# A change to a kernel

A Trainium2 kernel in Tile for eight cores. Each change is traced through the code before it is run; then its result is given, and at the end why.

## The inputs

From the reference program:

~~~python
kernel_name = 'mk_adaln_d1_jaxref_r8_43ea11'
~~~

The reference program's inputs, by name, type and shape, before any split over the cores:

~~~text
L0_attn_x: bfloat16 [4, 512, 256]
L0_attn_wq: bfloat16 [256, 256]
L0_attn_wk: bfloat16 [256, 64]
L0_attn_wv: bfloat16 [256, 64]
L0_attn_wo: bfloat16 [256, 256]
L0_ffn_gate_w: bfloat16 [16, 256]
L0_ffn_expert_up_w: bfloat16 [16, 352, 256]
L0_ffn_expert_down_w: bfloat16 [16, 256, 176]
L0_ffn_shared_up_w: bfloat16 [704, 256]
L0_ffn_shared_down_w: bfloat16 [256, 352]
L0_c: bfloat16 [4, 256]
L0_wmod: bfloat16 [256, 1536]
~~~

## The kernel

This version passes the check below.

~~~python
import contextlib
import math
import ml_dtypes
import numpy as np
import concourse.bass as bass
from concourse import mybir
from concourse.kernels.custom_comms.operand import get_peer_info
from concourse.libnrt import PhysicalAddress, logical_to_physical_core_id
ACT = mybir.ActivationFunctionType
ALU = mybir.AluOpType
AX = mybir.AxisListType
BF = mybir.dt.bfloat16
F32 = mybir.dt.float32
REPEAT = 2
GROUPS = [list(range(8))]
def input_shard_spec():
    return {
        "L0_attn_x": (("core_a", "core_b"), None, None),
        "L0_c": (("core_a", "core_b"), None),
    }
def _tables():
    f = np.arange(64)[None, :]
    p = np.arange(128)[:, None]
    masks = np.stack([2 * f + j >= p for j in range(2)]).astype(np.float32)
    ident = np.eye(128, dtype=np.float32)
    ones8 = np.zeros((128, 4, 32), np.float32)
    for i in range(4):
        ones8[:, i, 8 * i : 8 * i + 8] = 1
    key = np.arange(256)[None, :]
    caps = np.stack([np.where(key <= 2 * p + j, 3.3e38, -3.3e38) for j in range(2)]).astype(np.float32)
    b = ml_dtypes.bfloat16
    return masks.astype(b), ident.astype(b), ones8.reshape(128, 128).astype(b), caps.astype(b)
def kernel(tc, ins, outs):
    nc = tc.nc
    out = outs[0]
    x, c = ins["L0_attn_x"], ins["L0_c"]
    wq, wk, wv, wo = (ins["L0_attn_" + n] for n in ("wq", "wk", "wv", "wo"))
    gate_w, eu, ed = ins["L0_ffn_gate_w"], ins["L0_ffn_expert_up_w"], ins["L0_ffn_expert_down_w"]
    su, sd, wmod = ins["L0_ffn_shared_up_w"], ins["L0_ffn_shared_down_w"], ins["L0_wmod"]
    np_mask, np_id, np_ones8, np_cap = _tables()
    d_mask, d_id = nc.inline_tensor(np_mask, name="t_mask"), nc.inline_tensor(np_id, name="t_id")
    d_ones8 = nc.inline_tensor(np_ones8, name="t_ones")
    d_cap = nc.inline_tensor(np_cap, name="t_cap")
    with (
        tc.sbuf_pool(name="w", bufs=1) as w,
        tc.sbuf_pool(name="st", bufs=4) as st,
        tc.sbuf_pool(name="pp", bufs=8) as pp,
        tc.tile_pool(name="dp", bufs=1, space=bass.MemoryType.DRAM) as dp,
        tc.psum_pool(name="ps", bufs=3) as ps,
        tc.psum_pool(name="pm", bufs=2) as pm,
        contextlib.ExitStack() as es,
    ):
        ET = mybir.EngineType
        es.enter_context(tc.manual_schedule(engines={ET.PE, ET.Activation, ET.DVE, ET.Pool, ET.SP}))
        def S():
            return ps.tile([128, 2, 512], F32, name="s")
        def M(dt=F32):
            return pm.tile([128, 512 if dt == F32 else 1024], dt, name="m")
        xa = w.tile([128, 4, 256], BF, name="xa")
        xv = x[0].rearrange("(k p) d -> p k d", p=128)
        cT = w.tile([128, 2], BF, name="cT")
        wm = w.tile([128, 2, 1536], BF, name="wm")
        wmv = wmod[:, :].rearrange("(k p) n -> p k n", p=128)
        ident = w.tile([128, 128], BF, name="ident")
        ones8 = w.tile([128, 4, 32], BF, name="ones8")
        wqs = w.tile([128, 2, 288], BF, name="wqs")
        nc.vector.memzero(wqs[:, :, 256:288])
        wks = w.tile([128, 2, 64], BF, name="wks")
        wkp = w.tile([128, 2, 8, 32], BF, name="wkp")
        wvs = w.tile([128, 2, 64], BF, name="wvs")
        wos = w.tile([128, 2, 256], BF, name="wos")
        mask = w.tile([128, 64], BF, name="mask")
        cap = w.tile([128, 256], BF, name="cap")
        xo = w.tile([128, 2, 256], BF, name="xo")
        wdn = w.tile([128, 2, 16, 48], BF, name="wdn")
        sdn = w.tile([128, 2, 352], BF, name="sdn")
        gwT = w.tile([128, 2, 16], BF, name="gwT")
        suT = w.tile([128, 2, 704], BF, name="suT")
        euT = w.tile([128, 2, 5632], BF, name="euT")
        edT = w.tile([128, 1, 4096], BF, name="edT")
        nc.sync.dma_start(out=xa[:, 0:2], in_=xv[:, 0:2])
        nc.scalar.dma_start(out=cT[:], in_=c[0].rearrange("(k p) -> p k", p=128))
        nc.gpsimd.dma_start(out=ident[:], in_=d_id[:, :])
        nc.gpsimd.dma_start(out=ones8[:].rearrange("p a b -> p (a b)"), in_=d_ones8[:, :])
        nc.sync.dma_start(out=xa[:, 2:4], in_=xv[:, 2:4])
        nc.scalar.dma_start(out=wm[:, :, 0:512], in_=wmv[:, :, 0:512])
        nc.sync.dma_start(out=wks[:], in_=wk[:, :].rearrange("(k p) n -> p k n", p=128))
        nc.sync.dma_start(out=wqs[:, :, 0:256], in_=wq[:, :].rearrange("(k p) n -> p k n", p=128))
        nc.sync.dma_start(out=wvs[:], in_=wv[:, :].rearrange("(k p) n -> p k n", p=128))
        j = nc.sync.partition_id() % 2
        jpe = nc.tensor.partition_id() % 2
        nc.sync.dma_start(out=mask[:], in_=d_mask[bass.ds(j, 1)].squeeze(0))
        nc.sync.dma_start(out=xo[:], in_=x[0].rearrange("(t p two) d -> two p t d", two=2, p=128)[bass.ds(j, 1)].squeeze(0))
        nc.sync.dma_start(out=wm[:, :, 512:1536], in_=wmv[:, :, 512:1536])
        nc.sync.dma_start(out=wos[:], in_=wo[:, :].rearrange("(k p) n -> p k n", p=128))
        nc.sync.dma_start(out=sdn[:], in_=sd[:, :].rearrange("(k p) n -> p k n", p=128))
        for k in range(2):
            nc.sync.dma_start(out=wdn[:, k], in_=ed[:, k * 128 : (k + 1) * 128, 128:176].rearrange("e p i -> p e i"))
        nc.sync.dma_start(out=cap[:], in_=d_cap[bass.ds(j, 1)].squeeze(0))
        nc.sync.dma_start_transpose(out=gwT[:], in_=gate_w[:, :])
        nc.sync.dma_start_transpose(out=suT[:], in_=su[:, :])
        nc.sync.dma_start_transpose(out=euT[:], in_=eu[:, :, :].flatten_outer_dims())
        nc.sync.dma_start_transpose(out=edT[:], in_=ed[:, :, :].flatten_outer_dims()[:, 0:128])
        warm = w.tile([128, 512], BF, name="warm")
        nc.vector.memzero(warm[:])
        dum = w.tile([128, 2], F32, name="dum")
        nc.scalar.activation(dum[:], warm[:, 0:2], ACT.Exp)
        nc.vector.memzero(wkp[:])
        ebase = w.tile([128, 16], F32, name="ebase")
        mhalf = w.tile([128, 4], F32, name="mhalf")
        onec = w.tile([128, 1], BF, name="onec")
        nc.gpsimd.memset(onec[:], 1.0)
        gs = w.tile([128, 2, 8], F32, name="gs")
        cwb = w.tile([128, 2, 128], BF, name="cwb")
        nc.gpsimd.memset(mhalf[:], -0.5)
        nc.gpsimd.memset(ebase[:], math.e)
        nc.gpsimd.memset(gs[:], -1e30)
        nc.gpsimd.memset(cwb[:], 0.0)
        vpad = w.tile([128, 4, 8, 160], BF, name="vpad")
        nc.vector.memzero(vpad[:, 0:2].rearrange("p k g c -> p (k g c)").bitcast(F32))
        nc.gpsimd.memset(vpad[:, 2:4].rearrange("p k g c -> p (k g c)").bitcast(F32), 0.0)
        pw = M()
        def dummies(n):
            for _ in range(n):
                nc.tensor.matmul(pw[:], lhsT=warm[:, 0:128], rhs=warm[:], start=True, stop=True)
        dummies(14)
        sc = w.tile([128, 2], F32, name="sc")
        nc.scalar.activation(sc[:], cT[:], ACT.Exp, scale=-1.0)
        nc.vector.tensor_scalar_add(sc[:], sc[:], 1.0)
        nc.vector.reciprocal(sc[:], sc[:])
        scb = w.tile([128, 2, 128], BF, name="scb")
        scv = w.tile([128, 2], BF, name="scv")
        nc.vector.tensor_mul(scv[:], sc[:], cT[:])
        mods = w.tile([128, 8], F32, name="mods")
        def mod_mm(m0):
            p = M()
            for a in range(2):
                for dc in range(2):
                    for k in range(2):
                        o = (m0 + a) * 256 + dc * 128
                        nc.tensor.matmul(
                            p[:, 2 * a + dc : 2 * a + dc + 1], lhsT=wm[:, k, o : o + 128], rhs=scv[:, k : k + 1],
                            start=(k == 0), stop=(k == 1),
                        )
            return p
        def mod_evac(dst, p):
            nc.vector.tensor_copy(dst[:, 0:2], p[:, 0:2])
            nc.vector.tensor_scalar_add(dst[:, 2:4], p[:, 2:4], 1.0)
        def ln_stats(src, n):
            stt = st.tile([128, n, 6], F32, name="lnst")
            agg = st.tile([128, n, 2], F32, name="lnag")
            for b in range(n):
                nc.vector.bn_stats(out=stt[:, b], in_=src[:, b])
            for b in range(n):
                nc.vector.bn_aggr(out=agg[:, b], in_=stt[:, b])
            rs = st.tile([128, n], F32, name="lnrs")
            nc.vector.tensor_scalar_add(rs[:], agg[:, :, 1], 1e-5)
            nc.gpsimd.tensor_tensor(rs[:], rs[:], mhalf[:, 0:n], op=ALU.pow)
            return agg, rs
        def ln_norm(dst, src, n, agg, rs):
            for b in range(n):
                nc.vector.tensor_scalar(
                    dst[:, b], src[:, b], agg[:, b, 0:1], rs[:, b : b + 1], op0=ALU.subtract, op1=ALU.mult
                )
        xn = w.tile([128, 4, 256], BF, name="xn")
        hT = w.tile([128, 2, 256, 2], BF, name="hT")
        hflat = hT[:].rearrange("p c f two -> p c (f two)")
        QT = w.tile([128, 2, 2, 4, 128], BF, name="QT")
        KT = w.tile([128, 2, 512], BF, name="KT")
        def h_transpose(hf):
            if hf == 0:
                pt = ps.tile([128, 2, 1024], BF, name="s")
            else:
                pt = M(BF)[:].rearrange("p (c n) -> p c n", c=2)
            for dc in range(2):
                for kb in range(2):
                    nc.tensor.transpose(
                        pt[:, dc, kb * 128 : (kb + 1) * 128],
                        xn[:, 2 * hf + kb, dc * 128 : (dc + 1) * 128], ident[:],
                    )
            return pt
        def h_evac(hf, pt, dc, eng):
            o, i = hflat[:, dc, hf * 256 : (hf + 1) * 256], pt[:, dc, 0:256]
            if eng == "v":
                nc.vector.tensor_scalar(o, i, mods[:, 2 + dc : 3 + dc], mods[:, dc : dc + 1], op0=ALU.mult, op1=ALU.add)
            else:
                nc.scalar.activation(o, i, ACT.Identity, scale=mods[:, 2 + dc : 3 + dc], bias=mods[:, dc : dc + 1])
        def qk_mm(hf, t):
            p = S()
            for k in range(2):
                nc.tensor.matmul(
                    p[0:128, 1, 0:256], lhsT=wkp[:, k, 4 * t : 4 * t + 4].rearrange("p g d -> p (g d)")[:, 0:128],
                    rhs=hflat[:, k, hf * 256 : (hf + 1) * 256], start=(k == 0), stop=(k == 1),
                )
            for i in range(4):
                o = t * 128 + i * 8
                for k in range(2):
                    nc.tensor.matmul(
                        p[0:128, 0, i * 128 : (i + 1) * 128], lhsT=wqs[:, k, o : o + 128],
                        rhs=hT[:, k, hf * 128 : (hf + 1) * 128, bass.ds(jpe, 1)].squeeze(2),
                        start=(k == 0), stop=(k == 1),
                    )
            return p
        def kB_mm():
            p = M()
            for t in range(2):
                for k in range(2):
                    nc.tensor.matmul(
                        p[0:128, t * 256 : (t + 1) * 256],
                        lhsT=wkp[:, k, 4 * t : 4 * t + 4].rearrange("p g d -> p (g d)")[:, 0:128],
                        rhs=hflat[:, k, 256:512], start=(k == 0), stop=(k == 1),
                    )
            return lambda: nc.vector.tensor_copy(KT[0:128, :, 256:512], p[0:128].rearrange("p (t n) -> p t n", t=2))
        def qB_mm(t):
            p = M()
            for i in range(4):
                o = t * 128 + i * 8
                for k in range(2):
                    nc.tensor.matmul(
                        p[0:128, i * 128 : (i + 1) * 128], lhsT=wqs[:, k, o : o + 128],
                        rhs=hT[:, k, 128:256, bass.ds(jpe, 1)].squeeze(2), start=(k == 0), stop=(k == 1),
                    )
            return lambda: nc.vector.tensor_copy(QT[0:128, 1, t].rearrange("p i q -> p (i q)"), p[0:128])
        def k_evac(hf, t, p):
            nc.vector.tensor_copy(KT[0:128, t, hf * 256 : (hf + 1) * 256], p[0:128, 1, 0:256])
        def q_evac(hf, t, p, eng):
            f = nc.vector.tensor_copy if eng == "v" else nc.scalar.copy
            f(QT[0:128, hf, t].rearrange("p i q -> p (i q)"), p[0:128, 0])
        def v_mm(hf):
            pv = M()
            for kb in range(2):
                for k in range(2):
                    nc.tensor.matmul(
                        pv[:, kb * 64 : (kb + 1) * 64],
                        lhsT=hflat[:, k, (2 * hf + kb) * 128 : (2 * hf + kb + 1) * 128], rhs=wvs[:, k],
                        start=(k == 0), stop=(k == 1),
                    )
            return pv
        def v_evac(hf, pv):
            vc = st.tile([128, 16, 8], BF, name="vc")
            nc.vector.tensor_copy(vc[:].rearrange("p a d -> p (a d)"), pv[:, 0:128])
            nc.gpsimd.tensor_copy(
                vpad[:, 2 * hf : 2 * hf + 2].rearrange("p k g (i c) -> p (k g) i c", c=40)[:, :, :, 0:8],
                vc[:].unsqueeze(2).broadcast_to((128, 16, 4, 8)),
            )
        scale = 1.0 / math.sqrt(8)
        yT = w.tile([128, 2, 2, 128], BF, name="yT")
        def scores(hf, t, kb, mid, pre):
            nq = 64 if kb == 2 * hf + 1 else 128
            ss = []
            for rp in range(2):
                s = S()
                ss.append(s)
            for _ in range(REPEAT):
                for r in range(4):
                    nc.tensor.matmul(
                        ss[r // 2][:, r % 2, 0 : 4 * nq], lhsT=KT[32 * r : 32 * r + 32, t, kb * 128 : (kb + 1) * 128],
                        rhs=QT[32 * r : 32 * r + 32, hf, t, :, 128 - nq : 128], start=True, stop=True,
                    )
            if pre is not None:
                pre()
            res = []
            for rp in range(2):
                P = pp.tile([128, 2, 512], BF, name="P")
                nc.scalar.activation(P[:, :, 0 : 4 * nq], ss[rp][:, :, 0 : 4 * nq], ACT.Exp, scale=scale)
                if kb >= 2 * hf:
                    pd = P[:, :, 0 : 4 * nq].rearrange("p c (h q) -> p c h q", q=nq)[:, :, :, 0:64]
                    nc.vector.tensor_tensor(
                        pd, pd, mask[:].unsqueeze(1).unsqueeze(1).broadcast_to((128, 2, 4, 64)), op=ALU.mult
                    )
                res.append(P)
                if rp == 0 and mid is not None:
                    mid()
            return res
        def pv(hf, t, kb, Ps, nd, first, last):
            nq = 64 if kb == 2 * hf + 1 else 128
            for i in range(4):
                for a in range(2):
                    for r in range(4):
                        lhsT = vpad[:, kb, 4 * t + r, 32 * i : 32 * i + 32] if a == 0 else ones8[:, i]
                        nc.tensor.matmul(
                            nd[32 * r : 32 * r + 32, a * 256 + 128 - nq : a * 256 + 128], lhsT=lhsT,
                            rhs=Ps[r // 2][:, r % 2, i * nq : (i + 1) * nq],
                            start=(first and i == 0 and a == 0), stop=(last and i == 3),
                            tile_position=(0, 32 * r), skip_group_check=True,
                        )
        stray = w.tile([128, 4, 128], BF, name="stray")
        safe = w.tile([1, 2], mybir.dt.int32, name="safe")
        def check_range(hf):
            pk = M()
            for t in range(2):
                nc.tensor.matmul(pk[0:1, 0:128], lhsT=onec[:], rhs=stray[:, 2 * hf + t], start=(t == 0), stop=(t == 1))
            cnt = st.tile([1, 1], F32, name="cnt")
            nc.vector.tensor_reduce(cnt[:], pk[0:1, 0:128], axis=AX.X, op=ALU.add)
            nc.vector.tensor_scalar(safe[:, hf : hf + 1], cnt[:], 0.0, None, op0=ALU.is_equal)
        def load_ok(hf):
            return nc.values_load(
                safe[:, hf : hf + 1], min_val=0, max_val=1,
                skip_runtime_bounds_check_because="a comparison result, 0 or 1",
            )
        yrow = w.tile([128, 2, 128], BF, name="yrow")
        def safe_attention(hf, ok, more=None):
            nk = 256 * (hf + 1)
            with tc.If(ok < 1, preferred_fallthrough_block=True):
                b0 = M()
                b1 = M() if hf else b0
                sc0 = b0[:, 0:nk]
                pt = b1[:, 256 : 256 + nk // 2].bitcast(BF)
                py = b1[:, 240:248] if hf else b0[:, 400:408]
                with tc.For_i(0, 4) as i:
                    qi = st.tile([128, 2, 128], BF, name="f_q")
                    nc.vector.tensor_copy(qi[:], QT[:, hf, :, bass.ds(i, 1)].squeeze(2))
                    for t in range(2):
                        for r in range(4):
                            nc.tensor.matmul(
                                sc0, lhsT=qi[32 * r : 32 * r + 32, t],
                                rhs=KT[32 * r : 32 * r + 32, t, 0:nk], start=True, stop=True,
                            )
                            sm = st.tile([128, 512], F32, name="f_s")
                            nc.vector.tensor_tensor(sm[:, nk - 256 : nk], sc0[:, nk - 256 : nk], cap[:], op=ALU.min)
                            if hf:
                                nc.vector.tensor_copy(sm[:, 0:256], sc0[:, 0:256])
                            mx = st.tile([128, 1], F32, name="f_m")
                            nc.vector.tensor_reduce(mx[:], sm[:, 0:nk], axis=AX.X, op=ALU.max)
                            nc.vector.tensor_scalar(sm[:, 0:nk], sm[:, 0:nk], mx[:], scale, op0=ALU.subtract, op1=ALU.mult)
                            pr = st.tile([128, 512], BF, name="f_p")
                            nc.gpsimd.tensor_tensor(
                                pr[:, 0:nk], ebase[:, 0:1].broadcast_to((128, nk)), sm[:, 0:nk], op=ALU.pow
                            )
                            dn = st.tile([128, 1], F32, name="f_d")
                            nc.vector.tensor_reduce(dn[:], pr[:, 0:nk], axis=AX.X, op=ALU.add)
                            nc.vector.reciprocal(dn[:], dn[:])
                            for kb in range(nk // 128):
                                nc.tensor.transpose(
                                    pt[:, kb * 128 : (kb + 1) * 128], pr[:, kb * 128 : (kb + 1) * 128], ident[:]
                                )
                            pT = st.tile([128, 512], BF, name="f_pt")
                            nc.vector.tensor_copy(pT[:, 0:nk], pt[:, 0:nk])
                            for kb in range(nk // 128):
                                nc.tensor.matmul(
                                    py, lhsT=pT[:, kb * 128 : (kb + 1) * 128], rhs=vpad[:, kb, 4 * t + r, 0:8],
                                    start=(kb == 0), stop=(kb == nk // 128 - 1),
                                )
                            nc.vector.tensor_scalar(
                                yrow[:, t, bass.ds(32 * r + 8 * i, 8)], py, dn[:], None, op0=ALU.mult
                            )
                for t in range(2):
                    nc.tensor.transpose(pt[:, t * 128 : (t + 1) * 128], yrow[:, t], ident[:])
                nc.vector.tensor_copy(yT[:, :, hf], pt[:, 0:256].rearrange("p (t n) -> p t n", t=2))
                if more is not None:
                    more()
        def normalize(hf, t, nd):
            rec = st.tile([128, 128], F32, name="rec")
            nc.vector.reciprocal(rec[:], nd[:, 256:384])
            nc.vector.tensor_mul(yT[:, t, hf], nd[:, 0:128], rec[:])
            clip = st.tile([128, 128], F32, name="clip")
            nc.gpsimd.tensor_scalar(clip[:], rec[:], 1e-25, 1e20, op0=ALU.max, op1=ALU.min)
            nc.gpsimd.tensor_tensor(stray[:, 2 * hf + t], clip[:], rec[:], op=ALU.subtract)
        steps = []
        for hf in range(2):
            for t in range(2):
                kbs = [0, 1] if hf == 0 else [2, 3, 0, 1]
                for n, kb in enumerate(kbs):
                    steps.append((hf, t, kb, n == 0, n == len(kbs) - 1))
        state = {"pend": [], "nd": None}
        def flush_pv(keep):
            while len(state["pend"]) > keep:
                hf, t, kb, first, last, Ps = state["pend"].pop(0)
                if first:
                    state["nd"] = M()
                pv(hf, t, kb, Ps, state["nd"], first, last)
                if last:
                    normalize(hf, t, state["nd"])
        def att_step(n, mid=None, pre=None, lag=2):
            hf, t, kb, first, last = steps[n]
            state["pend"].append((hf, t, kb, first, last, scores(hf, t, kb, mid, pre)))
            flush_pv(lag)
        mods2 = w.tile([128, 4], F32, name="mods2")
        grow = w.tile([128, 2, 256], F32, name="grow")
        wdT = w.tile([128, 9, 256], BF, name="wdT")
        gtl = w.tile([128, 2, 16, 48], BF, name="gtl")
        utl = w.tile([128, 2, 16, 48], BF, name="utl")
        sel = w.tile([128, 22 * 128], BF, name="sel")
        def prep_mods():
            mod_evac(mods2, mod_mm(3))
        def prep_row(a):
            m = (2, 5)[a]
            pg = M()
            for k in range(2):
                nc.tensor.matmul(
                    pg[:, 0:256], lhsT=scb[:, k], rhs=wm[:, k, m * 256 : (m + 1) * 256], start=(k == 0), stop=(k == 1)
                )
            g = st.tile([128, 256], F32, name="gfl")
            gsg = st.tile([128, 256], F32, name="gsg")
            gab = st.tile([128, 256], F32, name="gab")
            nc.vector.tensor_copy(g[:], pg[:, 0:256])
            yield
            nc.vector.tensor_scalar(gsg[:], g[:], 0.0, 2.0, op0=ALU.is_ge, op1=ALU.mult)
            nc.vector.scalar_tensor_tensor(gab[:], g[:], -1.0, g[:], op0=ALU.mult, op1=ALU.max)
            nc.vector.tensor_scalar_max(gab[:], gab[:], 0.25)
            nc.vector.scalar_tensor_tensor(grow[:, a], gsg[:], 1.0, gab[:], op0=ALU.subtract, op1=ALU.mult)
        def prep_down(c0, eng=None):
            wf = wdn[:].rearrange("p k e i -> p k (e i)")
            n = min(4, 9 - c0)
            pw = M(BF)[:].rearrange("p (c n) -> p c n", n=256)
            for cc in range(c0, c0 + n):
                m = 96 if cc == 8 else 128
                for k in range(2):
                    srcw = wf[:, k, cc * 128 : (cc + 1) * 128] if cc < 6 else sdn[:, k, (cc - 6) * 128 : (cc - 6) * 128 + m]
                    nc.tensor.transpose(pw[0:m, cc - c0, k * 128 : (k + 1) * 128], srcw, ident[:])
            m = 96 if c0 == 8 else 128
            copy = nc.scalar.copy if eng is None else eng.tensor_copy
            return lambda: copy(wdT[0:m, c0 : c0 + n], pw[0:m, 0:n])
        def prep_pool():
            nc.gpsimd.tensor_copy(
                sel[:, 0:2048].rearrange("p (e n) -> p e n", n=128), ident[:, 0:16].unsqueeze(2).broadcast_to((128, 16, 128))
            )
            nc.gpsimd.tensor_copy(
                sel[:, 2048:2816].rearrange("p (e n) -> p e n", n=48), ident[:, 0:16].unsqueeze(2).broadcast_to((128, 16, 48))
            )
        def prep_tails():
            euv = euT[:].rearrange("p k (e i) -> p k e i", e=16)
            for k in range(2):
                nc.gpsimd.tensor_copy(gtl[:, k], euv[:, k, :, 128:176])
                nc.gpsimd.tensor_copy(utl[:, k], euv[:, k, :, 304:352])
        gtf, utf = gtl[:].rearrange("p k e i -> p k (e i)"), utl[:].rearrange("p k e i -> p k (e i)")
        x2 = w.tile([128, 2, 256], F32, name="x2")
        xn2 = w.tile([128, 2, 256], BF, name="xn2")
        h2T = w.tile([128, 2, 2, 128], BF, name="h2T")
        cwT = w.tile([128, 2, 128], BF, name="cwT")
        cwB = w.tile([128, 2, 22, 128], BF, name="cwB")
        cwD = [dp.tile([16, 128], BF, name=f"cwD{q}") for q in range(2)]
        def spread_main(q):
            nc.sync.dma_start(out=cwD[q][:], in_=cwT[0:16, q])
            nc.sync.dma_start(
                out=cwB[:, q, 0:16].rearrange("p a b -> p (a b)"),
                in_=cwD[q][:].rearrange("a b -> (a b)").unsqueeze(0).broadcast_to((128, 2048)),
            )
        def post(q):
            po = M()
            for t in range(2):
                nc.tensor.matmul(po[:, 0:256], lhsT=yT[:, t, q], rhs=wos[:, t], start=(t == 0), stop=(t == 1))
            yield
            nc.vector.tensor_mul(x2[:, q], po[:, 0:256], grow[:, 0])
            yield
            nc.vector.tensor_add(x2[:, q], x2[:, q], xo[:, q])
            yield
            stt = st.tile([128, 6], F32, name="lnst2")
            agg = st.tile([128, 2], F32, name="lnag2")
            rs = st.tile([128, 1], F32, name="lnrs2")
            nc.vector.bn_stats(out=stt[:], in_=x2[:, q])
            yield
            nc.vector.bn_aggr(out=agg[:], in_=stt[:])
            yield
            nc.vector.tensor_scalar_add(rs[:], agg[:, 1:2], 1e-5)
            nc.gpsimd.tensor_tensor(rs[:], rs[:], mhalf[:, 0:1], op=ALU.pow)
            yield
            nc.vector.tensor_scalar(xn2[:, q], x2[:, q], agg[:, 0:1], rs[:], op0=ALU.subtract, op1=ALU.mult)
            yield
            pt = M(BF)
            for dc in range(2):
                nc.tensor.transpose(pt[:, dc * 128 : (dc + 1) * 128], xn2[:, q, dc * 128 : (dc + 1) * 128], ident[:])
            yield
            for dc in range(2):
                nc.vector.tensor_scalar(
                    h2T[:, q, dc], pt[:, dc * 128 : (dc + 1) * 128], mods2[:, 2 + dc : 3 + dc], mods2[:, dc : dc + 1],
                    op0=ALU.mult, op1=ALU.add,
                )
            yield
        def gate_a(q):
            pl = M()
            for dc in range(2):
                nc.tensor.matmul(pl[:, 0:16], lhsT=h2T[:, q, dc], rhs=gwT[:, dc], start=(dc == 0), stop=(dc == 1))
            return pl
        def gate_x(q, pl):
            lg = pl[:, 0:16]
            mx = st.tile([128, 1], F32, name="mx")
            nc.vector.tensor_reduce(mx[:], lg, axis=AX.X, op=ALU.max)
            lm = st.tile([128, 16], F32, name="lm")
            nc.vector.tensor_scalar(lm[:], lg, mx[:], None, op0=ALU.subtract)
            ex = st.tile([128, 16], F32, name="ex")
            nc.gpsimd.tensor_tensor(ex[:], ebase[:], lm[:], op=ALU.pow)
            return lm, ex
        def gate_b(q, lm, ex):
            nc.vector.tensor_reduce(gs[:, q, 0:4], lm[:].rearrange("p (g e) -> p g e", g=4), axis=AX.X, op=ALU.max)
            yield
            m8 = st.tile([128, 8], F32, name="m8")
            gr = st.tile([128, 8], F32, name="gr")
            nc.vector.max(m8[:], gs[:, q])
            nc.vector.memset(m8[:, 2:8], 1.0)
            yield
            nc.vector.match_replace(gr[:], m8[:], gs[:, q], 2.0)
            yield
            nc.vector.tensor_scalar(gr[:, 0:4], gr[:, 0:4], 2.0, -1e30, op0=ALU.not_equal, op1=ALU.mult)
            yield
            msk = st.tile([128, 16], F32, name="msk")
            nc.vector.tensor_tensor(
                msk[:].rearrange("p (g e) -> p g e", g=4), gr[:, 0:4].unsqueeze(2).broadcast_to((128, 4, 4)),
                lm[:].rearrange("p (g e) -> p g e", g=4), op=ALU.add,
            )
            yield
            e8 = st.tile([128, 8], F32, name="e8")
            er = st.tile([128, 16], F32, name="er")
            nc.vector.max(e8[:], msk[:])
            nc.vector.memset(e8[:, 4:8], 1.0)
            yield
            nc.vector.match_replace(er[:], e8[:], msk[:], 2.0)
            yield
            sm = st.tile([128, 1], F32, name="sm")
            nc.vector.tensor_reduce(sm[:], ex[:], axis=AX.X, op=ALU.add)
            cw = st.tile([128, 16], F32, name="cw")
            ws = st.tile([128, 1], F32, name="ws")
            nc.vector.scalar_tensor_tensor(cw[:], er[:], 2.0, ex[:], op0=ALU.is_equal, op1=ALU.mult)
            yield
            nc.vector.tensor_reduce(ws[:], cw[:], axis=AX.X, op=ALU.add)
            yield
            nc.vector.scalar_tensor_tensor(ws[:], sm[:], 1e-20, ws[:], op0=ALU.mult, op1=ALU.add)
            yield
            nc.vector.reciprocal(ws[:], ws[:])
            yield
            nc.vector.tensor_scalar(cwb[:, q, 0:16], cw[:], ws[:], None, op0=ALU.mult)
            yield
        def gate_c(q):
            pc = M(BF)
            nc.tensor.transpose(pc[:, 0:128], cwb[:, q], ident[:])
            return lambda: nc.vector.tensor_copy(cwT[:, q], pc[:, 0:128])
        def spread(q, c0, vec=False):
            n = min(8, 22 - c0)
            pb = S()
            for cc in range(n):
                o = (c0 + cc) * 128
                nc.tensor.matmul(
                    pb[:, cc // 4, (cc % 4) * 128 : (cc % 4 + 1) * 128], lhsT=sel[:, o : o + 128], rhs=cwT[:, q],
                    start=True, stop=True,
                )
            (nc.vector.tensor_copy if vec else nc.scalar.copy)(
                cwB[:, q, c0 : c0 + n].rearrange("p a b -> p (a b)"), pb[:].rearrange("p a b -> p (a b)")[:, 0 : n * 128]
            )
        shared = [(suT, cc * 128, suT, 352 + cc * 128, wdT[: 96 if cc == 2 else 128, 6 + cc], None) for cc in range(3)]
        main = [(euT, e * 352, euT, e * 352 + 176, edT[:, 0, e * 256 : (e + 1) * 256], e) for e in range(16)]
        tail = [(gtf, cc * 128, utf, cc * 128, wdT[:, cc], 16 + cc) for cc in range(6)]
        order = [shared[2]] + shared[0:2] + main + tail
        groups = [order[0:1]] + [order[a : a + 4] for a in range(1, 25, 4)]
        mine = w.tile([128, 2, 256], BF, name="mine")
        avs, late = {}, {}
        def up(q, n, via_act=False):
            g = groups[n]
            m = 96 if len(g) == 1 else 128
            gu = S()
            for b, ch in enumerate(g):
                for a in range(2):
                    for k in range(2):
                        src, o = ch[2 * a], ch[2 * a + 1]
                        po = a * 256 + (b % 2) * 128
                        nc.tensor.matmul(
                            gu[0:m, b // 2, po : po + 128], lhsT=src[:, k, o : o + m], rhs=h2T[:, q, k],
                            start=(k == 0), stop=(k == 1),
                        )
            sg = pp.tile([128, 4, 128], BF, name="sg")
            if (q, n) not in avs:
                avs[q, n] = pp.tile([128, 4, 128], BF, name="av", bufs=14)
            av = avs[q, n]
            nb = len(g)
            hb = (nb + 1) // 2
            wd = min(nb, 2) * 128
            sgv = sg[:].rearrange("p (h b) t -> p h (b t)", h=2)
            avv = av[:].rearrange("p (h b) t -> p h (b t)", h=2)
            nc.scalar.activation(sgv[0:m, 0:hb, 0:wd], gu[0:m, 0:hb, 0:wd], ACT.Silu)
            uv = gu[0:m, 0:hb, 256 : 256 + wd]
            if via_act:
                ub = pp.tile([128, 4, 128], BF, name="ub")
                uv = ub[:].rearrange("p (h b) t -> p h (b t)", h=2)[0:m, 0:hb, 0:wd]
                nc.scalar.copy(uv, gu[0:m, 0:hb, 256 : 256 + wd])
            late[q, n] = lambda: nc.vector.tensor_mul(avv[0:m, 0:hb, 0:wd], sgv[0:m, 0:hb, 0:wd], uv)
        def gated(q, n):
            late[q, n]()
        def weigh(q, n, eng):
            g, av = groups[n], avs[q, n]
            rt = [b for b in range(len(g)) if g[b][5] is not None]
            if rt:
                b0, c0 = rt[0], g[rt[0]][5]
                eng.tensor_tensor(
                    av[:, b0 : len(g)], av[:, b0 : len(g)], cwB[:, q, c0 : c0 + len(rt)], op=ALU.mult
                )
        accs = {}
        def down(q, n, stop=False):
            if q not in accs:
                accs[q] = M()
            g = groups[n]
            m = 96 if len(g) == 1 else 128
            for b, ch in enumerate(g):
                nc.tensor.matmul(
                    accs[q][:, 0:256], lhsT=avs[q, n][0:m, b], rhs=ch[4][0:m],
                    start=(n == 0 and b == 0), stop=(stop and b == 3),
                )
        def finish(q):
            yq = st.tile([128, 256], F32, name="yq")
            nc.vector.tensor_mul(yq[:], accs[q][:, 0:256], grow[:, 1])
            nc.vector.tensor_add(mine[:, q], yq[:], x2[:, q])
        got = [w.tile([128, 8, 256], BF, name=f"got{q}") for q in range(2)]
        def collect(q):
            ov = out[:, :, :].rearrange("b (t p two) d -> t p b two d", two=2, t=2)[q]
            recv = cc.sems[q]
            for arm in tc.SwitchCoreId([mybir.EngineType.Pool], n=128):
                rank = arm.logical % 8
                cores = [
                    PhysicalAddress.from_phys(
                        logical_to_physical_core_id(arm.logical - rank + r, arm.node_id_4), node_id=arm.node_id_4
                    )
                    for r in range(8)
                ]
                if rank:
                    peer = get_peer_info(cores[rank], cores[0])
                    cc.remote_dma(
                        got[q][:, rank], mine[:, q], remote_sem=recv, pid=peer.peer_pid,
                        routing_id=peer.peer_routing_id, dma_engine_mask=peer.peer_dma_mask,
                    )
                else:
                    total = sum(get_peer_info(cores[r], cores[0]).peer_dma_mask.bit_count() for r in range(1, 8))
                    cc.wait_inc(recv, total, acquire=[got[q][:]])
            gv = got[q][:].rearrange("p (b two) d -> p b two d", two=2)
            nc.sync.dma_start(out=ov[:, 0, 0], in_=mine[:, q])
            nc.scalar.dma_start(out=ov[:, 0, 1], in_=gv[:, 0, 1])
            nc.sync.dma_start(out=ov[:, 1:4], in_=gv[:, 1:4])
        def nx(g, n):
            for _ in range(n):
                next(g, None)
        stA = ln_stats(xa[:, 0:2], 2)
        stB = ln_stats(xa[:, 2:4], 2)
        pmod = mod_mm(0)
        nc.gpsimd.tensor_copy(wkp[:, :, :, 0:8], wks[:].rearrange("p k (g d) -> p k g d", d=8))
        ln_norm(xn[:, 0:2], xa[:, 0:2], 2, *stA)
        mod_evac(mods, pmod)
        ptA = h_transpose(0)
        h_evac(0, ptA, 0, "v")
        h_evac(0, ptA, 1, "a")
        ln_norm(xn[:, 2:4], xa[:, 2:4], 2, *stB)
        pA0 = qk_mm(0, 0)
        k_evac(0, 0, pA0)
        q_evac(0, 0, pA0, "a")
        pvA = v_mm(0)
        pA1 = qk_mm(0, 1)
        v_evac(0, pvA)
        ptB = h_transpose(1)
        k_evac(0, 1, pA1)
        q_evac(0, 1, pA1, "v")
        h_evac(1, ptB, 0, "v")
        h_evac(1, ptB, 1, "v")
        nc.gpsimd.tensor_copy(scb[:], scv[:].unsqueeze(2).broadcast_to((128, 2, 128)))
        prep_pool()
        evs = []
        att_step(0, lambda: kB_mm()())
        ev = qB_mm(0)
        att_step(1)
        ev()
        pvB = v_mm(1)
        v_evac(1, pvB)
        att_step(2)
        att_step(3)
        att_step(4)
        att_step(5, lambda: qB_mm(1)())
        att_step(6)
        r0 = prep_row(0)
        att_step(7, pre=prep_mods)
        nx(r0, 1)
        att_step(8, pre=lambda: check_range(0))
        nx(r0, 1)
        ok0 = load_ok(0)
        safe_attention(0, ok0)
        prep_tails()
        for q in range(2):
            nc.gpsimd.memset(got[q][:].rearrange("p r d -> p (r d)").bitcast(F32), 0.0)
        r1 = prep_row(1)
        att_step(9)
        p0 = post(0)
        att_step(10, lag=3)
        nx(p0, 1)
        att_step(11, lag=4)
        nx(p0, 6)
        flush_pv(1)
        nx(p0, 3)
        flush_pv(0)
        gp, dv = nc.gpsimd, nc.vector
        p1 = post(1)
        up(0, 0)
        s0 = gate_x(0, gate_a(0))
        g0 = gate_b(0, *s0)
        nx(g0, 1)
        gated(0, 0)
        up(0, 1, via_act=True)
        nx(p1, 1)
        nx(g0, 1)
        nx(p1, 2)
        gated(0, 1)
        up(0, 2, via_act=True)
        nx(p1, 1)
        nx(g0, 1)
        nx(p1, 1)
        nx(g0, 1)
        nx(p1, 1)
        nx(g0, 1)
        gated(0, 2)
        up(0, 3, via_act=True)
        nx(g0, 2)
        nx(p1, 1)
        gated(0, 3)
        up(0, 4, via_act=True)
        nx(p1, 1)
        nx(g0, 1)
        nx(p1, 1)
        nx(g0, 1)
        check_range(1)
        nx(g0, 3)
        up(0, 5, via_act=True)
        ok1 = load_ok(1)
        safe_attention(1, ok1, lambda: nx(post(1), 20))
        gc = gate_c(0)
        gc()
        spread_main(0)
        s1 = gate_x(1, gate_a(1))
        g1 = gate_b(1, *s1)
        nx(g1, 1)
        gated(0, 4)
        nx(g1, 1)
        up(0, 6, via_act=True)
        nx(g1, 2)
        gated(0, 5)
        spread(0, 16)
        nx(g1, 1)
        up(1, 0)
        nx(g1, 1)
        gated(0, 6)
        cc = es.enter_context(
            tc.collective(replica_groups=GROUPS, shared_outs=[got[0][:], got[1][:]], sems=2)
        )
        cc.wait_entry_barrier(synchronizes=[got[0][:], got[1][:]])
        nx(g1, 1)
        ev0 = prep_down(8)
        ev0()
        gated(1, 0)
        up(1, 1)
        nx(r1, 1)
        gated(1, 1)
        nx(r1, 1)
        nx(g1, 20)
        ev0 = prep_down(4)
        ev0()
        up(1, 2)
        gc = gate_c(1)
        gated(1, 2)
        gc()
        spread_main(1)
        up(1, 3)
        ev0 = prep_down(0)
        ev0()
        gated(1, 3)
        up(1, 4)
        down(0, 0)
        gated(1, 4)
        weigh(0, 1, dv)
        weigh(0, 2, gp)
        weigh(0, 3, gp)
        weigh(0, 4, gp)
        up(1, 5)
        spread(1, 16)
        gated(1, 5)
        weigh(0, 5, dv)
        up(1, 6)
        down(0, 1)
        gated(1, 6)
        weigh(0, 6, dv)
        down(0, 5)
        down(0, 6)
        weigh(1, 5, dv)
        weigh(1, 6, gp)
        for n in (2, 3, 4):
            down(0, n, stop=n == 4)
        finish(0)
        collect(0)
        weigh(1, 1, dv)
        weigh(1, 2, dv)
        weigh(1, 3, dv)
        weigh(1, 4, dv)
        for n in (0, 5, 6, 1, 2, 3, 4):
            down(1, n, stop=n == 4)
        finish(1)
        collect(1)
        es.close()
~~~

## The check

Each version is built for the chip and then run in the instruction-level simulator with its race detector on. The run must end, and the outputs must be finite and agree with the reference within bounds. A version can fail by a data race, a semaphore race, a deadlock, NaN or inf, wrong values, a read of memory that it has not written, or a refusal by the build. The simulator fills memory that was never written with NaN and refuses most reads of bytes that still belong to an earlier tile. Tile gives a tile its slot at its first write; tiles of one tag take their slots in the order in which the code first writes them, while other ready work may be reordered; a deadlock over slots is found when the kernel is built.

## Change 1, to the kernel above

~~~diff
--- before.py
+++ after.py
@@ -705,82 +705,80 @@
         nx(p1, 1)
         gated(0, 3)
         up(0, 4, via_act=True)
+        nx(g0, 1)
+        up(0, 5, via_act=True)
         nx(p1, 1)
-        nx(g0, 1)
+        check_range(1)
         nx(p1, 1)
-        nx(g0, 1)
-        check_range(1)
-        nx(g0, 3)
-        up(0, 5, via_act=True)
-        ok1 = load_ok(1)
-        safe_attention(1, ok1, lambda: nx(post(1), 20))
+        nx(g0, 4)
+        up(0, 6, via_act=True)
+        gated(0, 4)
         gc = gate_c(0)
         gc()
         spread_main(0)
+        ok1 = load_ok(1)
+        safe_attention(1, ok1, lambda: nx(post(1), 20))
         s1 = gate_x(1, gate_a(1))
         g1 = gate_b(1, *s1)
-        nx(g1, 1)
-        gated(0, 4)
-        nx(g1, 1)
-        up(0, 6, via_act=True)
         nx(g1, 2)
         gated(0, 5)
+        nx(g1, 2)
+        up(1, 0)
         spread(0, 16)
-        nx(g1, 1)
-        up(1, 0)
-        nx(g1, 1)
         gated(0, 6)
+        nx(g1, 2)
+        up(1, 1)
         cc = es.enter_context(
             tc.collective(replica_groups=GROUPS, shared_outs=[got[0][:], got[1][:]], sems=2)
         )
         cc.wait_entry_barrier(synchronizes=[got[0][:], got[1][:]])
         nx(g1, 1)
+        gated(1, 0)
         ev0 = prep_down(8)
         ev0()
-        gated(1, 0)
-        up(1, 1)
-        nx(r1, 1)
+        up(1, 2)
         gated(1, 1)
-        nx(r1, 1)
-        nx(g1, 20)
         ev0 = prep_down(4)
         ev0()
-        up(1, 2)
+        nx(g1, 20)
+        gated(1, 2)
+        up(1, 3)
         gc = gate_c(1)
-        gated(1, 2)
         gc()
         spread_main(1)
-        up(1, 3)
-        ev0 = prep_down(0)
-        ev0()
-        gated(1, 3)
-        up(1, 4)
-        down(0, 0)
-        gated(1, 4)
+        nx(r1, 1)
         weigh(0, 1, dv)
         weigh(0, 2, gp)
         weigh(0, 3, gp)
         weigh(0, 4, gp)
+        down(0, 0)
+        gated(1, 3)
+        up(1, 4)
+        ev0 = prep_down(0)
+        ev0()
+        nx(r1, 1)
+        down(0, 1)
+        gated(1, 4)
         up(1, 5)
         spread(1, 16)
+        weigh(0, 5, dv)
         gated(1, 5)
-        weigh(0, 5, dv)
+        down(0, 2)
         up(1, 6)
-        down(0, 1)
+        weigh(0, 6, gp)
+        down(0, 3)
         gated(1, 6)
-        weigh(0, 6, dv)
+        weigh(1, 5, dv)
+        weigh(1, 6, dv)
         down(0, 5)
-        down(0, 6)
-        weigh(1, 5, dv)
-        weigh(1, 6, gp)
-        for n in (2, 3, 4):
-            down(0, n, stop=n == 4)
+        down(0, 4)
+        down(0, 6, stop=True)
+        weigh(1, 1, dv)
+        weigh(1, 2, dv)
+        weigh(1, 4, gp)
         finish(0)
         collect(0)
-        weigh(1, 1, dv)
-        weigh(1, 2, dv)
         weigh(1, 3, dv)
-        weigh(1, 4, dv)
         for n in (0, 5, 6, 1, 2, 3, 4):
             down(1, n, stop=n == 4)
         finish(1)
~~~

### Trace

1. The diff in order.
 - After `up(0, 4)`: `nx(g0, 1)`, then `up(0, 5)` earlier (tags `s`, `sg`, `ub`, `av`). `check_range(1)` now sits between two `nx(p1, 1)` (tag `m`). Then `nx(g0, 4)`, `up(0, 6)`, `gated(0, 4)`.
 - `gate_c(0)`, `gc()`, `spread_main(0)` move before `load_ok(1)` and `safe_attention(1)`.
 - After the If: the `g1` steps are regrouped, `up(1, 0)` goes before `spread(0, 16)`, and `up(1, 1)` before the collective is entered.
 - `prep_down(8)`, `prep_down(4)`, `prep_down(0)`, `gate_c(1)` and `r1` shift.
 - `weigh` changes engine: (0,6) and (1,4) to Pool, (1,6) to Vector.
 - `down(0, n)` runs as 0, 1, 2, 3, 5, 4, 6 with `stop=True` on 6; some `weigh(1, n)` precede `finish(0)`.

2. Does `g0` finish before `gate_c(0)` reads `cwb[:, 0]`? `gate_b` has 12 yields, and the `cwb` write comes just before the twelfth. Unchanged calls give 1, 1, 3, 2 = 7. New calls give 1 (8) and 4 (12). The write `nc.vector.tensor_scalar(cwb[:, q, 0:16], ...)` precedes the transpose, so no zeros from the memset reach `cwT`.

3. Does `p1` finish? `post` has 9 yields. The calls before the hunk are 1, 2, 1, 1, 1, 1 = 7, so `xn2[:, 1]` is written. The new single calls are step 8 (transposes into `pt`) and step 9 (`h2T[:, 1]`). The total is 9.

4. With `check_range(1)` between steps 8 and 9, do the two `m` slots suffice? `pt` takes one slot at step 8 and `pk` the other. Earlier holders are `pl`, last read by `gate_x`'s `lm` line, and `po` of `p1`, last read by its `tensor_mul`; both readers stand earlier on Vector. Vector then runs the `pk` reduction and the `h2T` writes; neither awaits a third slot. `gate_c(0)`'s `pc` next takes `pt`'s slot, whose last read is step 9, above it in the code. No cycle forms. `pk` reads `stray[:, 2]` and `stray[:, 3]`, which `normalize(1, t)` wrote before the last `flush_pv(0)` returned.

5. `safe_attention(1)` allocates `b0` and `b1`, both slots. The holders are `pk` (read by `tensor_reduce`) and `pc` (read by `gc()`), both read before the If in program order. `more` then runs `post(1)`, rewriting `x2`, `xn2` and `h2T` of q=1. Does any q=1 reader now precede the If? `gate_a(1)` and `up(1, 0)` are both after it. The work moved ahead of the If, `up(0, 6)`, `gated(0, 4)`, `gate_c(0)`, `gc()` and `spread_main(0)`, is all q=0. The path through the fallback therefore still feeds every reader.

6. `spread_main(0)` ahead of the branch: the first DMA reads `cwT[0:16, 0]` and writes `cwD[0]`; the second reads `cwD[0]`. The Trainium skill says that two DMAs on one queue are not ordered and that the second needs the first's completion semaphore. Both accesses name the tile `cwD[0]`, so the dependency is visible and the wait is generated. The fallback touches neither `cwT`, `cwD` nor `cwB`, so a DMA still in flight at the branch meets no other access.

7. The three `s` slots (two banks each; 6 + 2 = 8 banks in all). `up(0, 4..6)` have `via_act=True`, so their `gu` is released by Activation's two reads, both issued inside `up`. After the If: `up(1, 0)` holds one until `gated(1, 0)`, `spread(0, 16)` holds one until its Activation copy, and `up(1, 1)` takes the third. `up(1, 2)` comes after `gated(1, 0)`. `up(1, 3)` follows `gated(1, 2)`, `up(1, 4)` follows `gated(1, 3)`, and `up(1, 5)` follows `gated(1, 4)`. `spread(1, 16)` then makes two held, and `up(1, 6)` comes after `gated(1, 5)`. No tile waits for a release written after it.

8. Tags `sg` and `ub`: each has 8 slots, and at most three `sg` tiles are open (n = 4, 5, 6 of q=0). `av` has 14 slots for 14 tiles. Each `late[q, n]` is set by `up` before its `gated`.

9. `g1` counts 2, 2, 2, 1, 20: it is exhausted before `gate_c(1)`, so `cwb[:, 1]` is written. `r1` gets its two calls: the first does `pg` and its copy, the second writes `grow[:, 1]`, before `finish(0)`.

10. `weigh` inputs. Group 5 reads `cwB` entries 14 to 17, group 6 reads 18 to 21. For q=0, `spread(0, 16)` and `spread_main(0)` stand well before; for q=1, `spread_main(1)` and `spread(1, 16)` precede `weigh(1, 5, dv)` and `weigh(1, 6, dv)`. `gated(0, 6)` precedes `weigh(0, 6, gp)`, and `gated(1, 4)` precedes `weigh(1, 4, gp)`. Pool operands are bf16 SBUF tiles; the Trainium skill's PSUM page bars Pool only from PSUM. No group is weighed twice or omitted: q=0 has 1-6, q=1 has 5, 6, 1, 2, 4, 3.

11. `down(0, ...)`: the start flag occurs only at n=0, b=0; that call is first. The order 0, 1, 2, 3, 5, 4, 6 covers each group once, and group 6 has four chunks, so `stop and b == 3` fires on the final matmul. Weights: n=0 needs `wdT` 8 (`prep_down(8)`), n=1 needs 6 and 7 (`prep_down(4)`), n=5 needs 0 and 1, n=6 needs 2 to 5 (`prep_down(0)` and `prep_down(4)`). For each of these calls the evacuations that it needs stand above it.

12. Could `prep_down(0)` inside the open accumulation clear its bits? The Trainium skill says on its PSUM page that `first_mm` clears the whole bank of the quadrants written. `accs[0]` and `pw` are two live `m` tiles, each one bank, so the cleared bank is another one. Slots: `accs[0]` plus `pw`, exactly two; `pw` is released by `ev0()`. `accs[1]` comes after `finish(0)`.

13. Collective: the Pool memsets of `got` stand earlier, and `finish(0)` writes `mine[:, 0]` before `collect(0)`. On Pool, `weigh(1, 4, gp)` comes before `collect(0)` and needs only `gated(1, 4)` and `cwB` of q=1, neither of which awaits the collective.

14. Forecast: no step leaves a fault open. The riskiest new access is `check_range(1)`'s `pk` while `pt` is still unread; the second `nx(p1, 1)` before `gate_c(0)` closes it by releasing `pt`. Next is the earlier `spread_main(0)`, closed by the twelfth `g0` step above `gate_c(0)`. A pass is expected.

Verdict before the run: it passes the check (chance of passing: 86 in 100).

### Result

The version passed the check.

## Why change 1 passed

A near version deadlocked:

~~~text
concourse.bass_interp.DeadlockException: Deadlock detected!
Tile m_1371 (needed by I-1370, BassTileConditionalBlock from kernel.py::304) is waiting for a slot of tag 'm' (without tag= or offset=, a tile's tag is its name) of pool 'pm' (bufs=2); only 1 of that tag's slots is held (by m_1361), but this control-flow block can't start until as many are free as its body uses.
If the tiles on a line above must be live at the same time, raise bufs= for their tag or give some of them another tag.
Core 0, ins I-1593, InstMatmult from kernel.py::473 deadlocked waiting for instruction I-1590, InstTensorScalarPtr from kernel.py::465 to complete in instruction I-1593
[cut]
~~~

From that version to this one:

~~~diff
--- before.py
+++ after.py
@@ -715,9 +715,9 @@
         gated(0, 4)
         gc = gate_c(0)
+        gc()
+        spread_main(0)
         ok1 = load_ok(1)
         safe_attention(1, ok1, lambda: nx(post(1), 20))
         s1 = gate_x(1, gate_a(1))
-        gc()
-        spread_main(0)
         g1 = gate_b(1, *s1)
         nx(g1, 2)
~~~

The easiest place to break is tag `m` (pool `pm`, `bufs=2`) at the block of `safe_attention(1, ...)`. For `hf=1` its body writes both `b0` and `b1`, so both slots must be free before the block starts. `gate_c(0)` now writes `pc`, an `m` tile, ahead of that block. The line that keeps it right is `gc()`: its `tensor_copy` into `cwT[:, 0]` is the last read of `pc`, and it stands before `load_ok(1)` and the block. `check_range(1)`'s `pk` is also read before it, by `tensor_reduce`, so no slot is held.

The near version differs only in placing `gc()` and `spread_main(0)` after the block and after `gate_x(1, gate_a(1))`. Its message says the `BassTileConditionalBlock` lacks slots of `m`, one being held by `m_1361`, and that the block cannot start until as many are free as its body uses. `m_1361` is `pc`: in the near version no other `m` tile written before the block still has a read after it. Its release follows the block in Vector's order, while the block awaits the release: a cycle. The matmul I-1593 waiting on I-1590 is likely `gate_a(1)` behind the `h2T` write of `post(1)`, a consequence. The rule on the block's slots comes from the message; the tile lifetimes come from the code. The failure arises at build, so no program reaches a chip.

The trace in hindsight. One clause is false: step 2 ends by saying that no zeros from the memset reach `cwT`, but `gate_c` transposes all 128 columns of `cwb[:, 0]`, and columns 16 to 127 still hold the memset's zeros; only rows 0 to 15 of `cwT` come from the twelfth step's write, and that part holds. Step 4's claim that `pc` takes `pt`'s slot is not settled by the code, since Vector reads `pk` before it runs step 9; no cycle forms with either slot. Step 5 decided it: it names the two `m` holders as "`pk` (read by `tensor_reduce`) and `pc` (read by `gc()`)", both read before the If, which is the order that the near version breaks. It counts `b0` and `b1` but leaves out the `po` and `pt` of `post(1)` inside the same block; the pass settles that doubt for the build. The recounts hold: 12 yields in `gate_b` reached as 7 + 1 + 4, 9 in `post` as 7 + 1 + 1, and `cwB` entries 14 to 17 and 18 to 21. Step 14 ranked `pk` beside an unread `pt` as the riskiest access, whereas the placement of `gc()` against the block is what the near version shows to fail.

To carry over. When a PSUM tile's producer moves ahead of a Tile conditional block that uses every slot of the same tag, check that the tile's last reader moves ahead of the block as well.
